# A change to a kernel

A Trainium2 kernel in Tile. Each change is traced through the code before it is run; then its result is given, and at the end why.

## The kernel

This version passes the check below. Parts that the changes do not touch are left out, as marked.

~~~python
import itertools
import math
from contextlib import ExitStack
import concourse.bass as bass
import concourse.tile as tile
from concourse import mybir
from concourse.bass import ds
from concourse.masks import make_identity
from concourse._compat import with_exitstack
F32 = mybir.dt.float32
BF16 = mybir.dt.bfloat16
F32R = mybir.dt.float32r
F16 = mybir.dt.float16
I32 = mybir.dt.int32
I16 = mybir.dt.int16
AF = mybir.ActivationFunctionType
OP = mybir.AluOpType
AX = mybir.AxisListType
# ... lines 19 to 21 left out
P = 128
FAR = 16383
LN_EPS = 1e-5
# ... lines 25 to 29 left out
def gnn_moe_kernel(
    ctx: ExitStack,
    tc: tile.TileContext,
    x: bass.AP,
    src: bass.AP,
    dst: bass.AP,
    gnn_w: bass.AP,
    gnn_b: bass.AP,
    prelu_a: bass.AP,
    wr: bass.AP,
    br: bass.AP,
    w1: bass.AP,
    b1: bass.AP,
    w2: bass.AP,
    b2: bass.AP,
    gamma: bass.AP,
    beta: bass.AP,
    out: bass.AP,
):
    nc = tc.nc
    N, D = x.shape
    (E,) = src.shape
    NE, _, FF = w1.shape
    NT = -(-N // P)
    ND = D // P
    NF = FF // P
    NCH = -(-E // P)
    NSB = -(-NCH // P)
    NPAD = NT * P
    NC = -(-NPAD // (2 * P))
    NPR = NC * P
    PK = 2 * NT
# ... lines 62 to 74 stand in the diff
    GE = GC * P
    NQ = 14
    NGT = (NT - 4) * QT // (NQ + QT)
    NDT = NT - NGT
    G0 = NDT - 1 - -(-NGT * NQ // QT)
    GM = -(-GC // NQ)
    assert E >= GE and NQ > QT and G0 >= 2
    const = ctx.enter_context(tc.tile_pool(name="const", bufs=1))
    big = ctx.enter_context(tc.tile_pool(name="big", bufs=1))
    main = ExitStack()
    wide = main.enter_context(tc.tile_pool(name="wide", bufs=1))
    ap = main.enter_context(tc.tile_pool(name="ap", bufs=1))
    slots = main.enter_context(tc.tile_pool(name="slots", bufs=1))
    op2 = main.enter_context(tc.tile_pool(name="oh", bufs=2))
    dram = ctx.enter_context(tc.tile_pool(name="dram", bufs=1, space=bass.MemoryType.DRAM))
    def rows_of(i):
        return min(P, N - i * P)
    def node_rows(i):
        r = rows_of(i)
        return [(0, i * P, r)] + ([(r, 0, P - r)] if r < P else [])
    def bcast_row(pool, v, name, eng):
        t = pool.tile([P, v.shape[0]], F32, name=name)
# ... lines 97 to 109 stand in the diff
    bad_i = big.tile([P, 1], I32, name="bad_i")
    mean2 = big.tile([P, NT], F32, name="mean2")
# ... lines 112 to 118 stand in the diff
    g_first = big.tile([P, NGT], F32, name="g_first")
    g_at = big.tile([P, NGT], I32, name="g_at")
    x1_d = dram.tile([NPAD, D], F32, name="x1_d")
    hp2 = [None] * NB_T
    pk_d = dram.tile([NSB * P * P, 2], F32, name="pk_d")
    ident_r = const.tile([P, P], F32R, name="ident_r")
    ident = ident_r.bitcast(F32)
    ident_b = const.tile([P, P], BF16, name="ident_b")
    iota_f = const.tile([P, P], F32, name="iota_f")
    ones = const.tile([P, P], F32, name="ones")
    acc = const.tile([P, D], F32, name="acc")
    back = const.tile([P, NE], F32, name="back")
    iota2 = wide.tile([P, P, 2], BF16, name="iota2")
    keyT = wide.tile([P, NPR], BF16, name="keyT")
    loT = wide.tile([P, NPR], BF16, name="loT")
    early = ap.tile([P, NT * P], F32, name="early", tag="a1")
    room = [0]
    def in_early(words, dtype):
        room[0] += words
        return early[:, room[0] - words : room[0]].bitcast(dtype)
    hk = []
    def h_room(i):
# ... lines 141 to 149 stand in the diff
    with ExitStack() as ph:
        ep = ph.enter_context(tc.tile_pool(name="ep", bufs=1))
        wp = ph.enter_context(tc.tile_pool(name="wp", bufs=1))
        xt_ = ph.enter_context(tc.tile_pool(name="xt_", bufs=2))
        ps_t = ph.enter_context(tc.tile_pool(name="ps_t", bufs=2, space=bass.MemoryType.PSUM))
        ps_h = ph.enter_context(tc.tile_pool(name="ps_h", bufs=2, space=bass.MemoryType.PSUM))
        ps_k = ph.enter_context(tc.tile_pool(name="ps_k", bufs=1, space=bass.MemoryType.PSUM))
        ps_c = ph.enter_context(tc.tile_pool(name="ps_c", bufs=1, space=bass.MemoryType.PSUM))
        fullb = E // (P * P)
        rest = E - fullb * P * P
        rrows, rcols = rest // P, rest % P
        edges = slots.tile([P, 2, NSB, P], I32, name="edges", tag="s1")
        def load_edges(t, v, pad, eng):
# ... lines 163 to 174 left out
            if rcols:
                eng.dma_start(
                    out=t[rrows : rrows + 1, fullb, :rcols],
                    in_=v[E - rcols : E].rearrange("(o e) -> o e", o=1),
                )
            return t
        xbs, x_two = {}, [None]
        def x_load(i):
            if i % 2 == 0:
                x_two[0] = slots.tile([P, 2, TB, D], F32, name="xb", tag=f"s{2 + i // 2}")
            xb = x_two[0][:, i % 2]
            full = min(TB, N // P - i * TB)
            r0 = i * TB * P
            nc.sync.dma_start(
                out=xb[:, :full, :],
                in_=x[r0 : r0 + full * P, :].rearrange("(t p) d -> p t d", p=P),
            )
            for t in range(full, TB):
# ... lines 193 to 203 stand in the diff
        nc.gpsimd.iota(g_i, pattern=[[1, NW], [NW, P]], base=0, channel_multiplier=0)
        g_h = in_early(NG // 2, F16)
        nc.vector.tensor_copy(g_h, g_i)
        mean_m = ep.tile([P, P], F32, name="mean_m")
        nc.vector.memset(mean_m, 1.0 / D)
        ones_b = ep.tile([P, 1], BF16, name="ones_b")
# ... lines 210 to 217 stand in the diff
        nc.gpsimd.memset(acc, 0.0)
        nc.gpsimd.memset(mean2[:, NT - 1 :], 0.0)
        nc.gpsimd.memset(rstd2[:, NT - 1 :], 0.0)
        gi = ep.tile([P, 2 * NGT + 1], I32, name="gi")
# ... lines 222 to 233 stand in the diff
        g_before = ep.tile([P, NGT], F32, name="g_before")
        nc.vector.tensor_scalar(g_before, gi[:, NGT : 2 * NGT], float(NDT), None, op0=OP.is_lt)
        g_part = ep.tile([P, 1], F32, name="g_part")
        nc.vector.tensor_copy(g_part, gi[:, 2 * NGT :])
# ... lines 238 to 254 stand in the diff
        w_c = w_sb
        for k in range(ND):
            nc.vector.tensor_tensor(w_c[:, k, :], w_sb[:, k, :], pw[:, 0], OP.subtract)
        pcnt = ps_c.tile([P, P], F32, name="pcnt")
        s_f = ep.tile([P, NSB], F32, name="s_f")
        cmps = [in_early(NG // 2, BF16) for _ in range(2)]
        nc.vector.tensor_scalar(
            s_f, dst_r[:, :, 0], 0.5, 1.0 / (2 * WP), op0=OP.add, op1=OP.mult
        )
        for b in range(NSB):
            cmp_ = cmps[b % 2]
            nc.vector.tensor_scalar(cmp_, g_h, s_f[:, b : b + 1], None, op0=OP.is_gt)
            for w in range(NW):
                nc.tensor.matmul(
# ... lines 269 to 277 stand in the diff
        pk = slots.tile([P, NSB, P, 2], F32, name="pk", tag="s0")
        hi_i = pk.bitcast(I32)[:, :, :, 1]
        pk_at = pk_d.rearrange("(b p e) f -> p b (e f)", p=P, e=P)
        for b in (slice(0, NSB // 2), slice(NSB // 2, NSB)):
            nc.vector.tensor_scalar(
                hi_i[:, b, :], src_r[:, b, :], 7, None, op0=OP.arith_shift_right
            )
            nc.vector.scalar_tensor_tensor(
                pk[:, b, :, 0], dst_r[:, b, :], float(NT), hi_i[:, b, :], op0=OP.mult, op1=OP.add
            )
            nc.vector.scalar_tensor_tensor(
                pk[:, b, :, 1], hi_i[:, b, :], float(-P), src_r[:, b, :],
                op0=OP.mult, op1=OP.add,
            )
            nc.sync.dma_start(
# ... lines 293 to 299 stand in the diff
        def h_step(m, between):
            if m < NH:
                nt = min(2, NT - 2 * m)
                pt = ps_t.tile([P, 2, ND, P], F32, name="pt")
                for t in range(nt):
                    i, at = divmod(2 * m + t, TB)
                    for k in range(ND):
                        nc.tensor.transpose(
                            pt[:, t, k, :], xbs[i][:, at, k * P : (k + 1) * P], ident
                        )
                xT = xt_.tile([P, 2, ND, P], F32, name="xT")
                nc.scalar.copy(xT[:, :nt], pt[:, :nt])
                turned[m] = nt, xT
            between()
            if m > 0:
                nt, xT = turned.pop(m - 1)
                p = ps_h.tile([P, 2, D], F32, name="p")
                for t in range(nt):
                    for k in range(ND):
                        nc.tensor.matmul(
# ... lines 320 to 326 stand in the diff
                h_step(m, between)
                n -= 1
            return n == 0
        st = ep.tile([P, NT, 6], F32, name="st")
# ... lines 331 to 337 stand in the diff
        wins, runs = {}, {}
        for w in range(NW):
            wins[w] = in_early(WE, I32)
            nc.gpsimd.indirect_dma_start(
# ... lines 342 to 371 stand in the diff
            if u * HG >= NDT * P // 2:
                return
            s = slice(u * HG, (u + 1) * HG)
            pair = []
            at, room_ = 0, unit().bitcast(BF16)
            for v, m in ((loT, P), (keyT, PK)):
                oh = room_[:, at : at + HG * m].rearrange("p (q m t) -> p q m t", m=m, t=2)
                at += HG * m
                nc.vector.tensor_tensor(
                    oh,
                    iota2[:, :m, :].unsqueeze(1).to_broadcast([P, HG // 2, m, 2]),
                    v[:, s].rearrange("p (q t) -> p q t", t=2).unsqueeze(2)
                    .to_broadcast([P, HG // 2, m, 2]),
                    OP.is_equal,
# ... lines 386 to 392 stand in the diff
            s = slice(w * WP, (w + 1) * WP)
            nc.vector.tensor_tensor(
                key, runs[w][:, :, :, 0], q_n[:, s].unsqueeze(2).to_broadcast([P, WP, P]),
                OP.subtract,
            )
        def turn_keys(w):
            key = kts.pop(w)
            s = slice(w * WP, (w + 1) * WP)
            lo = runs[w].rearrange("p j e f -> p j (e f)").bitcast(BF16)
            lo = lo.rearrange("p j (e f) -> p j e f", f=4)
            pks = [ps_k.tile([P, WP, P], BF16, name=f"pk{i}") for i in range(2)]
            for j in range(WP):
                nc.tensor.transpose(pks[0][:, j, :], key[:, j, :], ident_b)
            for j in range(WP):
                nc.tensor.transpose(pks[1][:, j, :], lo[:, j, :, 3], ident_b)
            for v, pk_ in ((keyT, pks[0]), (loT, pks[1])):
                nc.scalar.copy(
# ... lines 410 to 428 stand in the diff
        search(2)
# ... lines 430 to 502 stand in the diff
        br_bc = bcast_row(const, br, "br_bc", nc.sync)
        wr_sb = const.tile([P, ND, NE], F32, name="wr_sb")
        nc.sync.dma_start(out=wr_sb, in_=wr.rearrange("(k p) e -> p k e", p=P))
        np_ = main.enter_context(tc.tile_pool(name="np", bufs=3))
        sp_ = main.enter_context(tc.tile_pool(name="sp", bufs=2))
        gp = main.enter_context(tc.tile_pool(name="gp", bufs=6))
        og = main.enter_context(tc.tile_pool(name="og", bufs=2))
        ps_g = main.enter_context(tc.tile_pool(name="ps_g", bufs=1, space=bass.MemoryType.PSUM))
        ps_a = main.enter_context(tc.tile_pool(name="ps_a", bufs=4, space=bass.MemoryType.PSUM))
        ps_o = main.enter_context(tc.tile_pool(name="ps_o", bufs=3, space=bass.MemoryType.PSUM))
        BG = 4
        NBG = P // 2 // BG
        NHG = P // 2 // HG
        NBH = HG // BG
        tiles, pouts, xs, x1s = {}, {}, {}, {}
        def counts(n, b):
            if n >= NDT:
# ... lines 520 to 522 left out
            pa = ps_a.tile([P, BG, 2, NT], F32, name="pa")
            for i in range(BG):
                w = n * (P // 2) + b * BG + i
                oh_lo, oh_key = ohs[w // HG]
                q, t = divmod(w % HG, 2)
# ... lines 528 to 531 left out
            nc.scalar.copy(
# ... lines 533 to 535 left out
        def own(n):
            a = tiles[n][:, n, :]
            nc.vector.tensor_tensor(a, a.bitcast(F32), ident, OP.add)
        def sums(n, h0, h1):
            if h0 == 0:
                pouts[n] = ps_o.tile([P, 2, D], F32, name="po")
            for h in range(h0, h1):
                g = (n + 1 + h) % NT
                nc.tensor.matmul(
                    pouts[n].rearrange("p k d -> p (k d)"), tiles[n][:, g, :],
                    hp2[g // TB][:, g % TB].rearrange("p k d -> p (k d)"),
                    start=(h == 0), stop=(h == NT - 1),
                )
        def load(n, name="xs"):
            xs[n] = np_.tile([P, D], F32, name=name, bufs=3 if name == "xs" else 1)
            for p0, r0, r in node_rows(n):
                nc.sync.dma_start(out=xs[n][p0 : p0 + r, :], in_=x[r0 : r0 + r, :])
        def node(n):
# ... lines 554 to 557 left out
            nc.vector.scalar_tensor_tensor(
                x1, x1, dinv[:, n : n + 1], b_bc, op0=OP.mult, op1=OP.add
            )
            low = sp_.tile([P, D], F32, name="low")
            nc.vector.scalar_tensor_tensor(low, x1, 0.0, a_bc, op0=OP.min, op1=OP.mult)
            nc.vector.scalar_tensor_tensor(x1, x1, 0.0, low, op0=OP.max, op1=OP.add)
            nc.vector.tensor_tensor(x1, x1, xs.pop(n), OP.add)
            nc.sync.dma_start(out=x1_d[n * P : (n + 1) * P, :], in_=x1)
        def stat(n):
            x1 = x1s.pop(n)
            st = np_.tile([P, 6], F32, name="st2")
            mv = np_.tile([P, 2], F32, name="mv2")
            nc.vector.bn_stats(st, x1)
            nc.vector.bn_aggr(mv, st)
            r = rows_of(n)
            nc.vector.tensor_copy(mean2[:r, n : n + 1], mv[:r, 0:1])
            rs = rstd2[:, n : n + 1]
            nc.vector.tensor_scalar(rs[:r], mv[:r, 1:2], LN_EPS, None, op0=OP.add)
            nc.scalar.activation(rs[:r], rs[:r], AF.Sqrt)
            nc.vector.reciprocal(rs[:r], rs[:r])
            nc.vector.scalar_tensor_tensor(
                acc[:r], x1[:r], rs[:r], acc[:r], op0=OP.mult, op1=OP.add
            )
        def g_edges(g):
            if g >= NGT:
                return
            for v, t in ((src, g_src), (dst, g_dst)):
                nc.gpsimd.indirect_dma_start(
                    out=t[:, g, :], out_offset=None, in_=v.rearrange("(e o) -> e o", o=1),
                    in_offset=bass.IndirectOffsetOnAxis(ap=g_at[:, g : g + 1], axis=0),
                )
        def g_less(g):
            if g >= NGT:
                return
            nc.vector.scalar_tensor_tensor(
# ... lines 593 to 624 stand in the diff
                if j < NGT * GC:
                    g_rows[j] = gp.tile([P, 2 * D], F32R, name="rows")
                    nc.gpsimd.indirect_dma_start(
                        out=g_rows[j], out_offset=None, in_=hl_d,
                        in_offset=bass.IndirectOffsetOnAxis(
                            ap=g_src[:, j // GC, j % GC : j % GC + 1], axis=0
                        ),
                    )
        def g_chunks(q):
            g, r = divmod(q, NQ)
            return g, range(r * GC // NQ, (r + 1) * GC // NQ) if 0 <= g < NGT else ()
        def g_hot(q):
# ... lines 637 to 640 left out
            for i, c in enumerate(chunks):
                nc.scalar.activation(oh[:, i, :], iota_f, AF.Abs, bias=g_neg[:, g, c : c + 1])
            oh = oh[:, : len(chunks), :]
            nc.scalar.activation(oh, oh.bitcast(F32), AF.Relu, scale=-1.0, bias=1.0)
        def g_sums(q):
# ... lines 646 to 648 left out
            n = NDT + g
            if chunks[0] == 0:
                pouts[n] = ps_g.tile([P, 2, D], F32, name="pg")
                nc.tensor.matmul(
                    pouts[n].rearrange("p k d -> p (k d)"), ident_r,
                    hp2[n // TB][:, n % TB].rearrange("p k d -> p (k d)"),
# ... lines 655 to 657 left out
            for i, c in enumerate(chunks):
                nc.tensor.matmul(
                    pouts[n].rearrange("p k d -> p (k d)"), oh[:, i, :],
                    g_rows.pop(g * GC + c), start=False, stop=(c == GC - 1),
                )
# ... lines 663 to 704 stand in the diff
                q = (n - G0) * NHG + c
                g_hot(q)
                one_hots((n + 1) * NHG + c + 1)
                for b in range(NBH):
                    counts(n + 1, c * NBH + b)
                sums(n, c * NT // NHG, (c + 1) * NT // NHG)
                done, since = divmod(q, NQ)
                done += NDT - 1
                if since == 0 and NDT <= done < NT:
                    node(done)
                if c == 1 and n > 0:
                    node(n - 1)
                    if n + 2 < NDT:
# ... lines 718 to 720 left out
                if since == 2 and NDT <= done < NT:
                    stat(done)
                if since == NQ - QT and NDT - 1 <= done < NT - 1:
                    load(done + 1, "xg")
                if c == 3 and n > 0:
                    stat(n - 1)
                g_sums(q)
                if since == 1 and q > 0:
# ... lines 729 to 739 stand in the diff
            stat(done)
        stat(NDT - 1)
        order.close()
    TN = 4
# ... lines 744 to 746 left out
    late = ctx.enter_context(tc.tile_pool(name="late", bufs=1))
    hp = ctx.enter_context(tc.tile_pool(name="hp", bufs=2))
    xp = ctx.enter_context(tc.tile_pool(name="xp", bufs=AH + 3))
# ... lines 750 to 758 left out
    def take(i):
        yt = xp.tile([P, TN, D], F32, name="yt")
        xt = xp.tile([P, TN, D], F32, name="xt")
        xT = hp.tile([P, ND, TN * P], F32, name="xT2", bufs=AH + 1)
        ahead[i] = yt, xT, xt
        fill(i)
    def fill(i):
        t0, nt = groups[i]
        nc.sync.dma_start(
            out=ahead[i][2][:, :nt, :],
            in_=x1_d[t0 * P : (t0 + nt) * P, :].rearrange("(t p) d -> p t d", p=P),
        )
    def turn(i, ps_x, eng):
        t0, nt = groups[i]
# ... lines 773 to 784 left out
    def biases(i):
        _, nt = groups[i]
# ... lines 787 to 793 left out
    with ExitStack() as ph:
# ... lines 795 to 801 left out
        def route(rp, ps_r, beside, turns):
            junk = rp.tile([P, NT], F32, name="junk")
# ... lines 804 to 845 left out
            first = [col("i0"), col("i1")]
# ... lines 847 to 884 left out
        def otherwise():
            bad = nc.values_load(bad_i[0:1, 0:1], min_val=0, max_val=1)
            with tc.For_i(0, bad), ExitStack() as ph:
                fp = ph.enter_context(tc.tile_pool(name="fp", bufs=1))
                ps_f = ph.enter_context(tc.tile_pool(name="ps_f", bufs=1, space=bass.MemoryType.PSUM))
                NCF = E // P
                left = E - NCF * P
                NTF = N // P
# ... lines 893 to 912 left out
                def degrees(c):
                    d_i = of_chunk(dst, c, FAR, "d_i")
                    h_i = fp.tile([P, 1], I32, name="h_i")
                    nc.vector.tensor_scalar(h_i, d_i, 7, None, op0=OP.arith_shift_right)
                    l_i = fp.tile([P, 1], I32, name="l_i")
                    nc.vector.tensor_scalar(l_i, d_i, P - 1, None, op0=OP.bitwise_and)
                    hl_f = fp.tile([P, 2], F32, name="hl_f")
                    nc.vector.tensor_copy(hl_f[:, 0:1], h_i)
                    nc.vector.tensor_copy(hl_f[:, 1:2], l_i)
                    oh_h = fp.tile([P, NT], F32, name="oh_h")
                    nc.vector.tensor_scalar(oh_h, iota_f[:, :NT], hl_f[:, 0:1], None, op0=OP.is_equal)
                    oh_l = fp.tile([P, P], F32, name="oh_l")
                    nc.vector.tensor_scalar(oh_l, iota_f, hl_f[:, 1:2], None, op0=OP.is_equal)
                    pd = ps_f.tile([P, D], F32, name="pg")[:, :NT]
                    nc.tensor.matmul(pd, oh_l, oh_h, start=True, stop=True)
                    nc.vector.tensor_tensor(deg_f, deg_f, pd, OP.add)
# ... lines 929 to 937 left out
                def layernorm_of(v, mean, rstd):
                    st = fp.tile([P, 6], F32, name="st_o")
# ... lines 940 to 954 left out
                def scaled_h(t):
# ... lines 956 to 960 left out
                    pt = ps_f.tile([P, ND, P], F32, name="pt_o")
# ... lines 962 to 972 left out
                    at = total[:, NTF, :] if t is None else (
# ... lines 974 to 980 left out
                def messages(c):
# ... lines 982 to 984 left out
                    nc.gpsimd.indirect_dma_start(
                        out=g_f, out_offset=None, in_=hs_d,
                        in_offset=bass.IndirectOffsetOnAxis(ap=s_i2, axis=0),
# ... lines 988 to 990 left out
                    with tc.For_i(0, NT) as t:
# ... lines 992 to 996 left out
                        at = total[:, ds(t, 1), :].rearrange("p o d -> p (o d)")
                        nc.vector.tensor_tensor(at, at, pg, OP.add)
                def first_out(t):
                    at = total[:, NTF, :] if t is None else (
# ... lines 1001 to 1007 left out
                    lo = fp.tile([P, D], F32, name="lo_o")
# ... lines 1009 to 1040 left out
        with ExitStack() as once:
            rp = once.enter_context(tc.tile_pool(name="rp", bufs=1))
            ps_r = once.enter_context(
                tc.tile_pool(name="ps_r", bufs=1, space=bass.MemoryType.PSUM)
# ... lines 1045 to 1071 left out
    with ExitStack() as ph:
        op_ = ph.enter_context(tc.tile_pool(name="op", bufs=3))
# ... lines 1074 to 1077 left out
        def layer_1(i):
            t0, nt = groups[i]
# ... lines 1080 to 1093 left out
        def layer_2(i):
            t0, nt = groups[i]
            yt, _, xt = ahead.pop(i)
            hT = hTs.pop(i)
            st = op_.tile([P, TN, 6], F32, name="st3")
            mv = op_.tile([P, TN, 2], F32, name="mv3")
            rs = op_.tile([P, TN], F32, name="rs3")
# ... lines 1101 to 1162 left out
~~~

## The check

Each version is built for the chip and then run in the instruction-level simulator with its race detector on. The run must end, and the outputs must be finite and agree with the reference within bounds. A version can fail by a data race, a semaphore race, a deadlock, NaN or inf, wrong values, a read of memory that it has not written, or a refusal by the build. The simulator fills memory that was never written with NaN and refuses most reads of bytes that still belong to an earlier tile. Tile gives a tile its slot at its first write; tiles of one tag take their slots in the order in which the code first writes them, while other ready work may be reordered; a deadlock over slots is found when the kernel is built.

## Change 1, to the kernel above

~~~diff
--- before.py
+++ after.py
@@ -62,13 +62,15 @@
     TB = 7
     WP = 5
     WE = 512
-    mu = 2.0 * E / N
+    mu = 1.0 * E / N
+    WD = 2 * WP
     spans = [
-        (max(0, int(j * mu - 6 * math.sqrt(j * mu))),
-         min(WE, P + int(j * mu + 6 * math.sqrt(j * mu)))) for j in range(WP)
+        (max(0, int(k * mu - 6 * math.sqrt(k * mu))),
+         min(WE, P + int(k * mu + 6 * math.sqrt(k * mu)))) for k in range(WD)
     ]
-    whole = [(0, WE)] * WP
+    whole = [(0, WE)] * WD
     assert NT % TB == 0 and D == 2 * P and N % 2 == 0 and PK <= P and E >= WE and NC % WP == 0
+    assert N % (2 * NC) == 0
     NB_T = NT // TB
     QT = 4
     GC = 36
@@ -97,13 +99,17 @@
         eng.dma_start(out=t, in_=v.partition_broadcast(P))
         return t
     NW = NC // WP
-    WA = 3
+    WA = 5
     HG = 16
     def unit():
         return op2.tile([P, HG * (P + PK) // 2], F32, name="unit")
-    assert HG * (P + PK) // 2 >= WP * P * 2
+    assert HG * (P + PK) // 2 >= WP * P * 2 <= TB * D and NB_T % 2 == 1
     HK = NT // 2
-    assert NT == 2 * HK + 1
+    RAW = 30
+    SQ = 4
+    SL = -(-(E - 1) // (SQ * P))
+    SLOT = [1, 2, 3, 5, 6, 0, 4]
+    assert NT == 2 * HK + 1 and HK < RAW <= NT and SL < 2 * D
     dinv = big.tile([P, NT], F32, name="dinv")
     rs = big.tile([P, NT], F32, name="rs")
     sc = big.tile([P, NT], F32, name="sc")
@@ -112,7 +118,14 @@
     rstd2 = big.tile([P, NT], F32, name="rstd2")
     hs_d = dram.tile([NPAD, D], F32, name="hs_d")
     hl_d = dram.tile([NPAD, 2 * D], F32, name="hl_d")
-    tot = big.tile([P, 4], F32, name="tot")
+    tot = big.tile([P, SQ + 2], F32, name="tot")
+    lb = big.tile([P, 2 * NC + 1], F32, name="lb")
+    lo_s = big.tile([P, NW, WD], F32, name="lo_s")
+    hi_s = big.tile([P, NW, WD], F32, name="hi_s")
+    st_f = big.tile([P, NW], F32, name="st_f")
+    real = big.tile([P, 1], F32, name="real")
+    so_i = big.tile([P, SQ], I32, name="so_i")
+    deg_d = dram.tile([P, 2 * NC], F32, name="deg_d")
     g_src = big.tile([P, NGT, GC], I32, name="g_src")
     g_dst = big.tile([P, NGT, GC], I32, name="g_dst")
     g_neg = g_dst.bitcast(F32)
@@ -141,9 +154,8 @@
         t = ap.tile([P, NT * P], F32, name="hk", tag=f"a{i}")
         hk.append((i * HK, HK, t[:, : HK * D].rearrange("p (t d) -> p t d", d=D)))
     h_room(0)
-    hk2 = wide.tile([P, 1, D], F32, name="hk2")
     def h_at(n, m=1):
-        i = min(n // HK, 2)
+        i = n // HK
         return hk[i][2][:, n - i * HK : n - i * HK + m, :]
     order = ExitStack()
     order.enter_context(tc.manual_schedule(engines={PE, DVE, ACT, SP, POOL}))
@@ -193,11 +205,13 @@
                 for p0, r0, r in node_rows(i * TB + t):
                     nc.sync.dma_start(out=xb[p0 : p0 + r, t, :], in_=x[r0 : r0 + r, :])
             xbs[i] = xb
+            if i == NB_T - 1:
+                xbs[NB_T] = x_two[0][:, 1].rearrange("p t d -> p (t d)")
         w_sb = ep.tile([P, ND, D], F32, name="w_sb")
         nc.scalar.dma_start(out=w_sb, in_=gnn_w.rearrange("(k p) n -> p k n", p=P))
         dst_r = load_edges(edges[:, 0], dst, FAR, nc.sync)
         src_r = load_edges(edges[:, 1], src, 0, nc.scalar)
-        for i in range(2):
+        for i in range(3):
             x_load(i)
         NG = NW * P
         g_i = in_early(NG, I32)
@@ -210,8 +224,8 @@
         nc.vector.memset(ones_b, 1.0)
         ident_0 = ep.tile([P, P], F32, name="ident_0")
         make_identity(nc, ident_0)
-        q_i = ep.tile([P, NC], I32, name="q_i")
-        nc.gpsimd.iota(q_i, pattern=[[2, NC]], base=0, channel_multiplier=2 * NC)
+        q_i = ep.tile([P, 2 * NC + 1], I32, name="q_i")
+        nc.gpsimd.iota(q_i, pattern=[[1, 2 * NC + 1]], base=0, channel_multiplier=2 * NC)
         iota_i = in_early(2 * P, I32).rearrange("p (i t) -> p i t", t=2)
         nc.gpsimd.iota(iota_i, pattern=[[1, P], [0, 2]], base=0, channel_multiplier=0)
         nc.gpsimd.memset(ones, 1.0)
@@ -222,12 +236,16 @@
         nc.gpsimd.iota(gi[:, :NGT], pattern=[[P, NGT]], base=NDT * P, channel_multiplier=0)
         nc.gpsimd.iota(gi[:, NGT : 2 * NGT], pattern=[[-1, NGT]], base=0, channel_multiplier=1)
         nc.gpsimd.iota(gi[:, 2 * NGT :], pattern=[[0, 1]], base=0, channel_multiplier=GC)
-        q_f = ep.tile([P, NC], F32, name="q_f")
+        q_f = ep.tile([P, 2 * NC + 1], F32, name="q_f")
         nc.vector.tensor_copy(q_f, q_i)
-        q_a = ep.tile([P, NC], F32, name="q_a")
+        q_a = ep.tile([P, 2 * NC + 1], F32, name="q_a")
         nc.vector.tensor_scalar(q_a, q_f, -1.0, 0.5, op0=OP.mult, op1=OP.add)
         q_n = ep.tile([P, NC], F32, name="q_n")
-        nc.vector.tensor_scalar(q_n, q_f, float(NT), None, op0=OP.mult)
+        nc.vector.tensor_scalar(
+            q_n, q_f[:, : 2 * NC].rearrange("p (c t) -> p c t", t=2)[:, :, 0], float(NT), None,
+            op0=OP.mult,
+        )
+        nc.vector.tensor_scalar(real, q_f[:, 0:1], float(N), None, op0=OP.is_lt)
         nc.vector.tensor_copy(ident_r, ident_0)
         nc.vector.tensor_copy(ident_b, ident_0)
         nc.vector.tensor_copy(g_first, gi[:, :NGT])
@@ -238,17 +256,13 @@
         nc.vector.tensor_copy(iota_f, iota_i[:, :, 0])
         nc.vector.tensor_copy(iota2, iota_i)
         nc.vector.tensor_scalar(back, iota_f[:, :NE], float(NE), None, op0=OP.subtract)
-        base = ep.tile([P, NW, WP], F32, name="base")
-        for j in range(WP):
-            for wa, wz, (e0, e1) in ((0, NW - 1, spans[j]), (NW - 1, NW, whole[j])):
-                nc.gpsimd.memset(
-                    base[:, wa:wz, j], e0 + (e1 - e0) / 2.0 if j < WA else float(e0)
-                )
-        none = ep.tile([P, NC], F32, name="none")
-        nc.vector.tensor_scalar(none, q_f, float(N), float(WE), op0=OP.is_ge, op1=OP.mult)
-        nc.vector.tensor_tensor(
-            base, base, none.rearrange("p (w j) -> p w j", j=WP), OP.add
-        )
+        base = ep.tile([P, NW, WD], F32, name="base")
+        for k, (e0, e1) in enumerate(spans):
+            nc.gpsimd.memset(
+                base[:, : NW - 1, k], e0 + (e1 - e0) / 2.0 if k < WA else float(e0)
+            )
+        nc.gpsimd.memset(base[:, NW - 1, :WA], WE / 2.0)
+        nc.gpsimd.memset(base[:, NW - 1, WA:], 0.0)
         pw = ps_h.tile([P, 2, D], F32, name="p")
         for k in range(ND):
             nc.tensor.matmul(pw[:, 0], mean_m, w_sb[:, k, :], start=(k == 0), stop=(k == ND - 1))
@@ -269,9 +283,8 @@
                     pcnt[:, w : w + 1], cmp_[:, w * P : (w + 1) * P], ones_b,
                     start=(b == 0 and w == 0), stop=(b == NSB - 1), skip_group_check=True,
                 )
-        st_f = ep.tile([P, NW], F32, name="st_f")
         st_i = ep.tile([P, NW], I32, name="st_i")
-        st_a = ep.tile([P, NW, WP], F32, name="st_a")
+        st_a = ep.tile([P, NW, WD], F32, name="st_a")
         nc.vector.tensor_scalar(st_f, pcnt[:, :NW], 1.0, 0.0, op0=OP.subtract, op1=OP.max)
         nc.vector.tensor_scalar(st_f, st_f, float(P), float(E - WE), op0=OP.mult, op1=OP.min)
         nc.vector.tensor_copy(st_i, st_f)
@@ -293,7 +306,7 @@
                 out=pk_at[:, b, :], in_=pk[:, b].rearrange("p b e f -> p b (e f)")
             )
         nc.vector.tensor_tensor(
-            st_a, st_f.unsqueeze(2).to_broadcast([P, NW, WP]), base, OP.add
+            st_a, st_f.unsqueeze(2).to_broadcast([P, NW, WD]), base, OP.add
         )
         turned = {}
         NH = -(-NT // 2)
@@ -320,7 +333,12 @@
                             p[:, t], xT[:, t, k, :], w_c[:, k, :],
                             start=(k == 0), stop=(k == ND - 1),
                         )
-                nc.scalar.copy(h_at(2 * (m - 1), nt), p[:, :nt])
+                n = 2 * (m - 1)
+                if n < RAW:
+                    nc.scalar.copy(h_at(n, nt), p[:, :nt])
+                else:
+                    for t in range(nt):
+                        parts(n + t, p[:, t])
         steps = iter(range(NH + 1))
         def h_some(n, between=lambda: None):
             for m in itertools.islice(steps, n):
@@ -331,7 +349,7 @@
         def x_stats(i):
             for t in range(TB):
                 nc.vector.bn_stats(st[:, i * TB + t, :], xbs[i][:, t, :])
-        r_f = ep.tile([P, NC], F32, name="r_f")
+        r_f = ep.tile([P, 2 * NC + 1], F32, name="r_f")
         r_i = ep.tile([P, NC], I32, name="r_i")
         junk = in_early(WE // 2, BF16)
         junk_a = in_early(WE // 2, BF16)
@@ -342,30 +360,50 @@
                 out=wins[w], out_offset=None, in_=dst.rearrange("(e o) -> e o", o=1),
                 in_offset=bass.IndirectOffsetOnAxis(ap=st_i[:, w : w + 1], axis=0),
             )
+        for k, (e0, e1) in enumerate(spans):
+            nc.gpsimd.memset(lo_s[:, : NW - 1, k], float(e0) if e0 > 0 else -1.0)
+            nc.gpsimd.memset(hi_s[:, : NW - 1, k], float(e1))
+        nc.gpsimd.memset(lo_s[:, NW - 1, :], -1.0)
+        nc.gpsimd.memset(hi_s[:, NW - 1, :], float(WE))
+        nc.gpsimd.memset(tot, 0.0)
+        nc.gpsimd.iota(so_i, pattern=[[SL, SQ]], base=0, channel_multiplier=SQ * SL)
+        def below(w, c, e0, e1):
+            nc.vector.tensor_scalar(
+                junk[:, e0:e1], wins[w][:, e0:e1], q_f[:, c : c + 1], 0.0,
+                op0=OP.is_lt, op1=OP.add, accum_out=r_f[:, c : c + 1],
+            )
         def search(w):
-            c0 = w * WP
-            for j, (e0, e1) in enumerate(spans if w < NW - 1 else whole):
-                c = c0 + j
-                if j < WA:
+            c0 = w * WD
+            for k, (e0, e1) in enumerate(spans if w < NW - 1 else whole):
+                c = c0 + k
+                if k < WA:
                     nc.scalar.activation(
                         junk_a[:, e0:e1], wins[w][:, e0:e1], AF.Sign, bias=q_a[:, c : c + 1],
                         accum_out=r_f[:, c : c + 1],
                     )
                 else:
-                    nc.vector.tensor_scalar(
-                        junk[:, e0:e1], wins[w][:, e0:e1], q_f[:, c : c + 1], 0.0,
-                        op0=OP.is_lt, op1=OP.add, accum_out=r_f[:, c : c + 1],
-                    )
-            for j0, j1, by in ((WA, WP, 1.0), (0, WA, -0.5)):
+                    below(w, c, e0, e1)
+            if w == NW - 1:
+                below(w, c0 + WD, 0, WE)
+                nc.vector.tensor_tensor(
+                    lb[:, c0 + WD :], r_f[:, c0 + WD :], st_f[:, w : w + 1], OP.add
+                )
+            for k0, k1, by in ((WA, WD, 1.0), (0, WA, -0.5)):
                 nc.vector.scalar_tensor_tensor(
-                    r_i[:, c0 + j0 : c0 + j1], r_f[:, c0 + j0 : c0 + j1], by, st_a[:, w, j0:j1],
+                    lb[:, c0 + k0 : c0 + k1], r_f[:, c0 + k0 : c0 + k1], by, st_a[:, w, k0:k1],
                     op0=OP.mult, op1=OP.add,
                 )
-            runs[w] = unit()[:, : WP * P * 2].rearrange("p (j e f) -> p j e f", j=WP, f=2)
-            for j in itertools.chain(range(WA, WP), range(WA)):
+            nc.vector.tensor_copy(
+                r_i[:, w * WP : (w + 1) * WP],
+                lb[:, c0 : c0 + WD].rearrange("p (j t) -> p j t", t=2)[:, :, 0],
+            )
+            at = xbs[NB_T - 1 + 1] if w == 2 else unit()
+            runs[w] = at[:, : WP * P * 2].rearrange("p (j e f) -> p j e f", j=WP, f=2)
+            for j in range(WP):
+                c = w * WP + j
                 nc.gpsimd.indirect_dma_start(
                     out=runs[w][:, j].rearrange("p e f -> p (e f)"), out_offset=None, in_=pk_d,
-                    in_offset=bass.IndirectOffsetOnAxis(ap=r_i[:, c0 + j : c0 + j + 1], axis=0),
+                    in_offset=bass.IndirectOffsetOnAxis(ap=r_i[:, c : c + 1], axis=0),
                 )
         ohs = {}
         def one_hots(u):
@@ -386,7 +424,6 @@
                 )
                 pair.append(oh)
             ohs[u] = pair
-        ev = slots.tile([P, NPR, 2], BF16, name="ev", tag=f"s{NB_T - 1}")
         kts = {}
         def keys(w):
             key = kts[w] = wp.tile([P, WP, P], BF16, name="key")
@@ -410,19 +447,62 @@
                     v.rearrange("s (p c) -> s p c", c=NC)[:, :, s],
                     pk_.rearrange("s c p -> s p c"),
                 )
-        def key_hots(w):
-            s = slice(w * WP, (w + 1) * WP)
-            k = keyT.rearrange("s (p c) -> s p c", c=NC)[:, :, s]
-            e = ev.rearrange("s (p c) j -> s p c j", c=NC)[:, :, s, :]
-            nc.vector.tensor_scalar(e[:, :, :, 0], k, float(NT), None, op0=OP.is_lt)
+        for i in range(3, NB_T):
+            x_load(i)
+        dm = ep.tile([P, NT], F32, name="dm")
+        va = ep.tile([P, NT], F32, name="va")
+        def x_rstd():
+            nc.vector.tensor_tensor(dm, st[:, :, 1], st[:, :, 4], OP.subtract)
+            nc.vector.tensor_tensor(va, st[:, :, 2], st[:, :, 5], OP.add)
+            nc.vector.scalar_tensor_tensor(dm, dm, 0.25, dm, op0=OP.mult, op1=OP.mult)
+            nc.vector.scalar_tensor_tensor(va, va, 1.0 / D, dm, op0=OP.mult, op1=OP.add)
+            nc.vector.tensor_scalar(va, va, LN_EPS, None, op0=OP.add)
+            nc.scalar.activation(rs, va, AF.Sqrt)
+            nc.vector.reciprocal(rs, rs)
+        deg = ep.tile([P, 2 * NC], F32, name="deg")
+        deg_r = ep.tile([NT, P], F32, name="deg_r")
+        def degrees():
+            nc.vector.tensor_tensor(deg, lb[:, 1:], lb[:, : 2 * NC], OP.subtract)
+            nc.vector.tensor_scalar(deg, deg, 0.0, real, op0=OP.max, op1=OP.mult)
+            nc.sync.dma_start(out=deg_d, in_=deg)
+            nc.sync.dma_start(
+                out=deg_r,
+                in_=deg_d.rearrange("p k -> (p k)")[:NPAD].rearrange("(t i) -> t i", i=P),
+            )
+        def scales():
+            pdeg = pcnt[:, NW : NW + NT]
+            nc.tensor.transpose(pdeg, deg_r, ident[:NT, :NT])
+            nc.scalar.activation(dinv, pdeg, AF.Sqrt, bias=1.0)
+            nc.vector.reciprocal(dinv, dinv)
+            nc.vector.tensor_tensor(sc, rs, dinv, OP.mult)
+        left = [min(TB, NT - i * TB) for i in range(NB_T)]
+        def parts(n, h):
+            i, t = divmod(n, TB)
+            if hp2[i] is None:
+                hp2[i] = slots.tile([P, TB, 2, D], F32R, name=f"hp{i}", tag=f"s{SLOT[i]}")
+            s = sc[:, n : n + 1]
+            hi, lo = (hp2[i][:, t, k, :] for k in range(2))
+            nc.scalar.activation(hi, h, AF.Copy, scale=s)
             nc.vector.scalar_tensor_tensor(
-                e[:, :, :, 1], k, float(2 * NT), e[:, :, :, 0], op0=OP.is_lt, op1=OP.subtract
-            )
-        for i in range(2, NB_T):
-            x_load(i)
+                lo, h, s, hi.bitcast(F32), op0=OP.mult, op1=OP.subtract
+            )
+            left[i] -= 1
+            if left[i] == 0:
+                nc.sync.dma_start(
+                    out=hl_d[i * TB * P : (i + 1) * TB * P, :]
+                    .rearrange("(t p) d -> p t d", p=P),
+                    in_=hp2[i].rearrange("p t k d -> p t (k d)").bitcast(F32),
+                )
+        kept = iter(range(RAW))
+        def kept_parts(k):
+            for n in itertools.islice(kept, k):
+                parts(n, h_at(n)[:, 0, :])
+        def turned_keys(w):
+            keys(w)
+            turn_keys(w)
         h_some(2)
         search(0)
-        h_some(2)
+        h_some(1)
         search(1)
         x_stats(0)
         h_some(2)
@@ -430,73 +510,55 @@
         x_stats(1)
         h_some(2)
         search(3)
+        x_stats(2)
+        h_some(2)
+        search(4)
+        degrees()
+        h_room(1)
+        x_stats(3)
+        turned_keys(0)
+        h_some(2)
+        x_stats(4)
+        turned_keys(1)
+        h_some(2)
+        x_stats(5)
         h_some(1)
-        search(4)
-        x_stats(2)
-        h_room(1)
-        hk.append((2 * HK, 1, hk2))
-        h_some(2)
-        dm = ep.tile([P, NT], F32, name="dm")
-        va = ep.tile([P, NT], F32, name="va")
-        for w in range(NW):
-            keys(w)
-            turn_keys(w)
-            if w + 3 < NB_T:
-                x_stats(w + 3)
-            if w + 4 == NB_T:
-                nc.vector.tensor_tensor(dm, st[:, :, 1], st[:, :, 4], OP.subtract)
-                nc.vector.tensor_tensor(va, st[:, :, 2], st[:, :, 5], OP.add)
-                nc.vector.scalar_tensor_tensor(dm, dm, 0.25, dm, op0=OP.mult, op1=OP.mult)
-                nc.vector.scalar_tensor_tensor(va, va, 1.0 / D, dm, op0=OP.mult, op1=OP.add)
-                nc.vector.tensor_scalar(va, va, LN_EPS, None, op0=OP.add)
-                nc.scalar.activation(rs, va, AF.Sqrt)
-            if w + 1 == NW:
-                nc.vector.reciprocal(rs, rs)
-            h_some(2 if w + 1 < NW else 1)
-            key_hots(w)
-        pdeg = pcnt[:, NW : NW + NT]
-        for n in range(NT):
-            nc.tensor.matmul(
-                pdeg[:, n : n + 1],
-                ev[:, n * P // 2 : (n + 1) * P // 2, :].rearrange("s i j -> s (i j)"), ones_b,
-                start=True, stop=True, skip_group_check=True,
-            )
-        deg = ep.tile([P, NT], F32, name="deg")
-        nc.vector.tensor_scalar(deg, pdeg, 1.0, None, op0=OP.add)
-        nc.scalar.activation(dinv, deg, AF.Sqrt)
-        nc.vector.reciprocal(dinv, dinv)
-        nc.vector.tensor_tensor(sc, rs, dinv, OP.mult)
-        def parts(n):
-            i, t = divmod(n, TB)
-            if t == 0:
-                hp2[i] = slots.tile([P, TB, 2, D], F32R, name=f"hp{i}", tag=f"s{i}")
-            h = h_at(n)[:, 0, :]
-            s = sc[:, n : n + 1]
-            hi, lo = (hp2[i][:, t, k, :] for k in range(2))
-            nc.scalar.activation(hi, h, AF.Copy, scale=s)
-            nc.vector.scalar_tensor_tensor(
-                lo, h, s, hi.bitcast(F32), op0=OP.mult, op1=OP.subtract
-            )
-        ns = iter(range(NT))
-        def some_parts(k):
-            for n in itertools.islice(ns, k):
-                parts(n)
-        made = 0
-        while h_some(1, lambda: some_parts(3)):
+        turned_keys(2)
+        x_stats(6)
+        h_some(1)
+        x_rstd()
+        h_some(1)
+        scales()
+        made = RAW // 2
+        while h_some(1, lambda: kept_parts(2)):
             made += 1
-            if made in (3, 5):
-                one_hots(made // 4)
+            if made == RAW // 2 + 2:
+                turned_keys(3)
+            if made == RAW // 2 + 4:
+                turned_keys(4)
+            if made in (RAW // 2 + 5, RAW // 2 + 7):
+                one_hots((made - RAW // 2 - 5) // 2)
+        kept_parts(21 - 2 * (NH + 1 - RAW // 2 - 1))
+        in_tile = ep.tile([NT, 1], F32, name="in_tile")
+        nc.vector.tensor_reduce(in_tile, deg_r, AX.X, OP.add)
+        many = ep.tile([NT, 2], F32, name="many")
+        nc.vector.tensor_scalar(
+            many[:, 0:1], g_before[:NT, 0:1], -1.0, 1.0, op0=OP.mult, op1=OP.add
+        )
+        nc.vector.scalar_tensor_tensor(
+            tot[:NT, SQ + 1 : SQ + 2], in_tile, float(GE), many[:, 0:1],
+            op0=OP.is_gt, op1=OP.mult,
+        )
+        g_sum = ep.tile([NT, NGT], F32, name="g_sum")
+        nc.vector.tensor_scalar(g_sum, g_before[:NT], in_tile, None, op0=OP.mult)
         pto = ps_h.tile([P, 2, D], F32, name="p")
-        nc.tensor.matmul(pto[:NT, 0, :P], deg, ones, start=True, stop=True)
-        tto = ep.tile([P, P], F32, name="tto")
-        nc.scalar.copy(tto[:NT], pto[:NT, 0, :P])
-        nc.tensor.matmul(pto[:, 1, :NGT], tto[:NT], g_before[:NT], start=True, stop=True)
+        nc.tensor.matmul(pto[:, 0, :NGT], ones[:NT], g_sum, start=True, stop=True)
         g_s = ep.tile([P, NGT], F32, name="g_s")
-        nc.vector.tensor_tensor(g_s, pto[:, 1, :NGT], g_first, OP.subtract)
-        nc.vector.tensor_scalar(g_s, g_s, 0.0, float(E - GE), op0=OP.max, op1=OP.min)
+        nc.vector.tensor_scalar(
+            g_s, pto[:, 0, :NGT], 0.0, float(E - GE), op0=OP.max, op1=OP.min
+        )
         nc.vector.tensor_scalar(g_at, g_s, g_part, None, op0=OP.add)
-        nc.vector.tensor_reduce(tot[:, 3:4], deg[:, NDT:], AX.X, OP.add)
-        nc.vector.tensor_reduce(tot[:, 0:1], deg, AX.X, OP.add)
+        nc.vector.tensor_scalar(so_i, so_i, float(E - 1 - SL), None, op0=OP.min)
     with main:
         b_bc = bcast_row(wide, gnn_b, "b_bc", nc.sync)
         a_bc = bcast_row(wide, prelu_a, "a_bc", nc.sync)
@@ -593,32 +655,60 @@
                 g_neg[:, g, :], g_dst[:, g, :], -1.0,
                 g_first[:, g : g + 1].to_broadcast([P, GC]), op0=OP.mult, op1=OP.add,
             )
+        sorts = []
+        def g_sorts():
+            for q in range(SQ):
+                t = gp.tile([P, 2 * D], I32, name="piece", tag="rows")
+                nc.gpsimd.indirect_dma_start(
+                    out=t[:, : SL + 1], out_offset=None, in_=dst.rearrange("(e o) -> e o", o=1),
+                    in_offset=bass.IndirectOffsetOnAxis(ap=so_i[:, q : q + 1], axis=0),
+                )
+                sorts.append(t)
+        def g_sorted(q):
+            t = sorts[q]
+            some = sp_.tile([P, D], F32, name="low").bitcast(BF16)[:, :SL]
+            nc.vector.scalar_tensor_tensor(
+                some, t[:, :SL], 0.0, t[:, 1 : SL + 1], op0=OP.add, op1=OP.is_gt,
+                accum_out=tot[:, q : q + 1],
+            )
         def g_check():
-            least = np_.tile([P, 1], F32, name="least", bufs=1)
-            nc.vector.tensor_reduce(least, keyT, AX.X, OP.min)
-            nc.vector.tensor_scalar(tot[:, 1:2], least, 0.0, None, op0=OP.is_lt)
-            some = sp_.tile([P, D], F32, name="low").bitcast(BF16)[:, : NGT * GC]
-            flat = g_neg.rearrange("p g c -> p (g c)")
-            nc.vector.tensor_scalar(some, flat, 0.5, None, op0=OP.is_lt)
-            nc.vector.scalar_tensor_tensor(
-                some, flat, 0.5 - P, some, op0=OP.is_gt, op1=OP.mult
-            )
-            nc.vector.tensor_reduce(tot[:, 2:3], some, AX.X, OP.add)
-            nc.vector.tensor_tensor(tot[:, 2:3], tot[:, 3:4], tot[:, 2:3], OP.subtract)
-            pt = ps_o.tile([P, 2, D], F32, name="po")[:, 0, :3]
-            nc.tensor.matmul(pt, ones, tot[:, :3], start=True, stop=True)
-            bad_f = np_.tile([P, 3], F32, name="bad_f", bufs=1)
+            K = 2 * NC
+            some = sp_.tile([P, D], F32, name="low")
+            rel, bad = some[:, : K + 1], some[:, K + 1 : 2 * K + 2 + NC]
+            first = sp_.tile([P, D], F32, name="low")[:, : K + 1]
+            nc.vector.tensor_scalar(first, lb, float(E), None, op0=OP.is_lt)
+            nc.vector.tensor_tensor(
+                rel[:, :K].rearrange("p (w k) -> p w k", k=WD),
+                lb[:, :K].rearrange("p (w k) -> p w k", k=WD),
+                st_f.unsqueeze(2).to_broadcast([P, NW, WD]), OP.subtract,
+            )
+            nc.vector.tensor_tensor(rel[:, K:], lb[:, K:], st_f[:, NW - 1 :], OP.subtract)
+            nc.vector.tensor_tensor(
+                bad[:, :K], rel[:, :K], hi_s.rearrange("p w k -> p (w k)"), OP.is_ge
+            )
+            nc.vector.tensor_scalar(bad[:, K : K + 1], rel[:, K:], float(WE), None, op0=OP.is_ge)
+            nc.vector.tensor_tensor(bad[:, : K + 1], bad[:, : K + 1], first, OP.mult)
+            nc.vector.tensor_tensor(
+                rel[:, :K], rel[:, :K], lo_s.rearrange("p w k -> p (w k)"), OP.is_le
+            )
+            nc.vector.tensor_tensor(bad[:, :K], bad[:, :K], rel[:, :K], OP.add)
+            a, z = (
+                lb[:, t : t + K].rearrange("p (c t) -> p c t", t=2)[:, :, k]
+                for t, k in ((0, 0), (1, 1))
+            )
+            nc.vector.tensor_tensor(bad[:, K + 1 :], z, a, OP.subtract)
             nc.vector.tensor_scalar(
-                bad_f[:, 0:1], pt[:, 0:1], float(E + NPAD), None, op0=OP.not_equal
-            )
-            nc.vector.scalar_tensor_tensor(
-                bad_f[:, 0:1], pt[:, 1:2], 0.5, bad_f[:, 0:1], op0=OP.is_gt, op1=OP.max
-            )
-            nc.vector.scalar_tensor_tensor(
-                bad_f[:, 0:1], pt[:, 2:3], float(NGT * P), bad_f[:, 0:1],
-                op0=OP.not_equal, op1=OP.max,
-            )
-            nc.vector.tensor_copy(bad_i, bad_f[:, 0:1])
+                bad[:, K + 1 :], bad[:, K + 1 :], float(P), None, op0=OP.is_gt
+            )
+            nc.vector.tensor_reduce(tot[:, SQ : SQ + 1], bad, AX.X, OP.add)
+            nc.vector.tensor_tensor(
+                tot[:, SQ : SQ + 1], tot[:, SQ : SQ + 1], real, OP.mult
+            )
+            pt = ps_o.tile([P, 2, D], F32, name="po")[:, 0, : SQ + 2]
+            nc.tensor.matmul(pt, ones, tot, start=True, stop=True)
+            bad_f = np_.tile([P, 1], F32, name="bad_f", bufs=1)
+            nc.vector.tensor_reduce(bad_f, pt, AX.X, OP.add)
+            nc.vector.tensor_scalar(bad_i, bad_f, 0.5, None, op0=OP.is_gt)
         g_rows, g_hots, g_put = {}, {}, itertools.count()
         def fetch(n):
             for j in itertools.islice(g_put, n):
@@ -663,42 +753,34 @@
             fetch(len(chunks))
         for n in range(3):
             load(n)
-        def keep(i):
-            nc.sync.dma_start(
-                out=hl_d[i * TB * P : (i + 1) * TB * P, :].rearrange("(t p) d -> p t d", p=P),
-                in_=hp2[i].rearrange("p t k d -> p t (k d)").bitcast(F32),
-            )
+        g_sorts()
+        for g in range(3):
+            g_edges(g)
         def counts_of(n, c):
             for b in range(NBH):
                 counts(n, c * NBH + b)
-        kept, summed = 0, 0
-        for n in ns:
-            parts(n)
-            if n % TB == TB - 1 or n == HK + 2:
-                for kept in range(kept, (n + 1) // TB):
-                    keep(kept)
-                kept = (n + 1) // TB
-            if n == HK + 2:
-                counts_of(0, 0)
-                counts_of(0, 1)
-                one_hots(2)
-            if n == HK + 5:
-                counts_of(0, 2)
-                one_hots(3)
-            if n == HK + 7:
-                counts_of(0, 3)
-            if n > HK + 7:
-                sums(0, summed, n)
-                summed = n
+        kept_parts(HK - 21)
+        counts_of(0, 0)
+        one_hots(2)
+        counts_of(0, 1)
+        one_hots(3)
+        kept_parts(2)
+        counts_of(0, 2)
+        kept_parts(2)
+        counts_of(0, 3)
+        kept_parts(RAW)
         own(0)
         one_hots(NHG)
         one_hots(NHG + 1)
-        sums(0, summed, NT)
-        for c in range(NHG):
+        sums(0, 0, NT // 2)
+        counts_of(1, 0)
+        one_hots(NHG + 2)
+        counts_of(1, 1)
+        one_hots(NHG + 3)
+        sums(0, NT // 2, NT)
+        for c in range(2, NHG):
             counts_of(1, c)
             one_hots(NHG + 2 + c) if c < 3 else None
-        for g in range(3):
-            g_edges(g)
         assert NHG == QT
         for n in range(1, NDT):
             for c in range(NHG):
@@ -729,11 +811,13 @@
                     g_edges(q // NQ + 3)
                 if since == 9 and q > 0:
                     g_less(q // NQ + 3)
+                if n == 1:
+                    g_sorted(c)
             if n == max(G0 - 2, 1):
                 for g in range(3):
                     g_less(g)
                 fetch(6)
-            if n == NDT - 3:
+            if n == max(G0 - 2, 1) + 2:
                 g_check()
         node(NDT - 1)
         if since < 2:
~~~

### Trace

1. The diff in order.
 - Constants: `mu` halves, `WD = 10`, spans per node, WA 5, RAW 30, SQ 4, SL, SLOT.
 - Big pool: `tot` [P, 6], `lb`, `lo_s`, `hi_s`, `st_f`, `real`, `so_i`; DRAM `deg_d`; `hk2` goes.
 - `x_load` gives `xbs[7]`; `q_i`, `q_f`, `q_a` get 51 columns; `none` goes; `base` becomes [P, NW, 10].
 - `h_step` calls `parts` from PSUM for n >= RAW; `search` writes `lb`, and `runs[2]` goes to `xbs[7]`.
 - `ev` and `key_hots` go; degrees come from `lb` through `deg_d` and a transpose into `pcnt`.
 - Schedule, gather starts, sortedness check and `g_check` are rewritten; counts and sums of nodes 0 and 1 are reordered.

2. Sizes. SLOT has seven entries, so NB_T = 7, NT = 49, HK = 24, NPAD = 6272, NC = 25, NW = 5. `N % 50 == 0` leaves N as 6150, 6200 or 6250. E is not printed; GC = 36 and the old window bounds fit a mean degree near 32 (about 200000 edges, NSB = 13, SL about 391). Those are used as examples.

3. Does each h tile go where it is read? Before the while loop the steps run 2+1+2+2+2+2+2+1+1+1 = 16, so m = 0..15, and the last evacuates n = 28, 29. m = 13 first writes n = 24, after `h_room(1)`; n = 22 ends hk[0]. The loop runs m = 16..25, evacuating n = 30 upward, which is exactly RAW. `sc` is set by `scales()` before m = 16, and all seven `x_stats` precede `x_rstd()`. Closed.

4. Is every kept node taken once? The ten trips take 2 each: 0..19. The call after takes 21 - 2*(26 - 15 - 1) = 1: node 20. Then 3, 2, 2 and the rest reach 30. `left` starts at 7 per tile, so each hp block is sent to `hl_d` after its seventh part; block 4 gets 30..34 first, then 28 and 29. Closed.

5. Do hp tiles overwrite live slots? hp4 takes s6, unused before. hp5 takes s0 (`pk`) at n = 35, after its stores. hp6 takes s4 at n = 42, in m = 22, when x tiles 28..41 were transposed by m = 20 and their statistics were done. hp0 takes the edges, hp1 and hp2 the first x tiles. hp3 takes s5 at n = 21, after x tile 48 and after `turned_keys(2)` read `runs[2]`. Tile orders each reuse by release. `xbs[7]` offers 7*256 = 1792 words for 1280. Closed.

6. Can the units deadlock? runs 0 and 1 take both; run 3 waits for `turned_keys(0)` and run 4 for `turned_keys(1)`. Those need DVE, PE and ACT work and gathers already issued ahead on POOL. DVE passes search(4) first, which of the gathers needs only `wins[4]`, also gathered earlier. `one_hots(0)` at made = 20 and `one_hots(1)` at 22 follow `turned_keys(3)` at 17 and `turned_keys(4)` at 19. Later, every `one_hots(u)` follows the counts that use u-2. No cycle.

7. Is `lb` right and complete? Five searches write 50 columns; the last adds column 50. ACT's Sign sum S gives count (L - S)/2, and base adds e0 + L/2. `deg` is the difference of neighbours, times `real`. N divisible by 50 makes `real` whole per partition. `deg_d` is stored in full, then its first 6272 values are loaded as [49, 128]; the transpose writes pcnt columns 5..53. Sqrt with bias 1.0 replaces the old add. The DRAM dependency is tracked, as a DMA completion semaphore must carry it.

8. Without `none`, may rows of absent nodes produce false keys? Their q is at least N, real dst at most N-1, so (dst - q)*NT + hi is at most -49 + 48 = -1. No one-hot index 0..97 matches. Runs beyond E meet FAR pads, as before. Closed.

9. PSUM: `parts` reads bank p on ACT and then DVE. The DVE op has one PSUM input, legal per the Trainium skill. Consecutive t put ACT and DVE on one bank, which would collide even for two reads; Tile serialises same-bank pairs within the tensor. `pcnt`'s earlier counts were read before the transpose. Pools total 2+2+2+1 = 7 banks.

10. Gather starts: `g_sum` holds each tile's edges where p < NDT+g; `ones[:NT]` sums 49 rows. The old self-loop subtraction goes with the old +1. Correct. The old removal of DVE and PE blocks leaves no reader of `ev` or `hk2`.

11. Pieces: four `rows` slots of six, released by `g_sorted` at n = 1. NGT = 10, NDT = 39, G0 = 3, so `fetch(6)` falls at the end of n = 1, after them. The start is clamped to E-1-SL, so SL+1 words end at E. `low` as bf16 has 512 elements for 391. `tot` is zeroed first, so column 5's rows past 49 are defined.

12. `g_check`: rel 51 + bad 76 = 127 of 256 words; both `low` slots fit bufs=2. z and a are lb columns 2c+2 and 2c. Can it flag good input? hi for k = 0 is 128, and rel may equal 128 when a block edge falls on a window's first node. With hundreds of windows that is plausible, so `bad_i` may become 1 and `otherwise` run.

13. Is that a failure? It is conservative: the fast degrees are still right then, and `otherwise` recomputes chunk by chunk under its own names. Its body is mostly left out; its printed part takes `dst` and constants, and touches none of the removed tiles. It costs time, and a run limit is not printed.

14. Early tile 0 and 1: `counts_of(0, 0)` follows nodes 0..23, freeing hk[0]; tile 1 follows `kept_parts(RAW)`, which finishes hk[1]. Its tags are in left-out lines. Space grows by under 1 KiB in big against 1 KiB freed from `hk2`.

15. No certain fault is found. The riskiest new access is `runs[2]` inside the s5 x tile, closed by `turned_keys(2)` preceding node 21. The conservative hi bound and the unseen fallback are the remaining risk. A pass is forecast.

Verdict before the run: it passes the check (chance of passing: 68 in 100).

### Result

The version passed the check.

## Why change 1 passed

A near version deadlocked:

~~~text
DeadlockException: Deadlock detected!
Tile a_t_1144 (needed by I-1150, InstTensorCopy from kernel.py::592) is waiting for a slot of tag 'a0' of pool 'ap' (bufs=1); all of that tag's slots are held by hk_107.
Tile pa_1172 (needed by I-1173, InstMatmult from kernel.py::588) is waiting for a slot of tag 'pa' (without tag= or offset=, a tile's tag is its name) of pool 'ps_a' (bufs=4); all of that tag's slots are held by pa_1145, pa_1151, pa_1157, pa_1163.
Tile unit_1196 (needed by I-1197, InstTensorTensor from kernel.py::415) is waiting for a slot of tag 'unit' (without tag= or offset=, a tile's tag is its name) of pool 'oh' (bufs=2); all of that tag's slots are held by unit_1013, unit_1169.
[cut]
~~~

From that version to this one:

~~~diff
--- before.py
+++ after.py
@@ -386,4 +386,7 @@
             if w == NW - 1:
                 below(w, c0 + WD, 0, WE)
+                nc.vector.tensor_tensor(
+                    lb[:, c0 + WD :], r_f[:, c0 + WD :], st_f[:, w : w + 1], OP.add
+                )
             for k0, k1, by in ((WA, WD, 1.0), (0, WA, -0.5)):
                 nc.vector.scalar_tensor_tensor(
@@ -527,5 +530,4 @@
         h_some(1)
         scales()
-        h_some(1)
         made = RAW // 2
         while h_some(1, lambda: kept_parts(2)):
@@ -674,5 +676,5 @@
             some = sp_.tile([P, D], F32, name="low")
             rel, bad = some[:, : K + 1], some[:, K + 1 : 2 * K + 2 + NC]
-            first = np_.tile([P, D], F32, name="xs")[:, : K + 1]
+            first = sp_.tile([P, D], F32, name="low")[:, : K + 1]
             nc.vector.tensor_scalar(first, lb, float(E), None, op0=OP.is_lt)
             nc.vector.tensor_tensor(
~~~

The change could most easily break where the first neighbour-count tile takes over the slot of `hk[0]`. The copy in `counts_of(0, 0)` writes a tile that the message puts in tag `a0`, bufs=1, still held by `hk_107`. Under `manual_schedule`, parts traced after that copy cannot run before it, so every reader of nodes 0..23 must be traced earlier.

In the passing version 16 steps precede the loop. Ten trips of `kept_parts(2)` take 20 nodes, `kept_parts(21 - 2 * (NH + 1 - RAW // 2 - 1))` takes 1, and `kept_parts(HK - 21)` takes 3, which makes 24 = HK.

The near version has one more `h_some(1)` after `scales()`. Its loop makes nine trips, while the formula still assumes ten: 18 + 1 + 3 = 22. Nodes 22 and 23 fall to the `kept_parts(2)` after `counts_of(0, 1)`, behind the copy that waits for their release. That is the first line of the message.

The rest follows: four `pa` tiles await ACT, `pa_1172` is a fifth, and `unit_1196` likely waits for `unit_1013`, which the stalled counts still have to read. The rule is the build's slot rule, shown by the message; the counts come from the code.

On a chip. No chip run of this version is shown, and a pass in the simulator leaves that open.

The trace in hindsight. The forecast was right. Step 4's count (20, then 1, then 3) together with step 14's "`counts_of(0, 0)` follows nodes 0..23, freeing hk[0]" decided it; the near version misses that condition by two nodes. It also lacks the write of `lb` column 50 that step 7 counts and `degrees()` reads, a separate fault that the printed lines of the message do not report. Step 2 assumed E, step 13 rested on the left-out body of `otherwise`, and step 14 on left-out tags, of which the message now prints `a0`. The pass settles that the build finds room and no slot cycle, and that the outputs are right on the path taken. It does not show whether step 12's `is_ge` test against 128 set `bad_i`.

To carry over. When a manually ordered kernel moves a step into or out of a counted loop, recount how many reads of a single-buffered tile are traced before the next tile of its tag is first written, because a formula that assumes the trip count does not follow the move.
